# A change to a kernel

A Trainium2 kernel in raw Bass for eight cores. Each change is traced through the code before it is run; then its result is given, and at the end why.

## The inputs

From the reference program:

~~~python
kernel_name = 'mk_conv_seq_d1_conv_nchw128_f72050'
_drawn_inputs = setup_inputs
def setup_inputs(seed: int = 0):
    np.random.seed(seed)
    _w = jnp.asarray
    def _rec_inputs():
        import jax
        import jax.numpy as jnp
        _gk = jax.random.key(seed)
        x = -0.0003957 + 1 * jax.random.normal(jax.random.fold_in(_gk, 1), (32, 128, 56, 56), jnp.float32)
        return x
    x = _rec_inputs()
    def _L0_conv_setup():
        import jax, jax.numpy as jnp
        import numpy as np
        WL_W = 8
        WL_A = 8
        EPS = 1e-05
        def _quant_ste(x, bits):
            n = float(2 ** (bits - 1) - 1)
            s = jnp.max(jnp.abs(x)) + 1e-12
            xq = jnp.round(x / s * n) / n * s
            return x + jax.lax.stop_gradient(xq - x)
        def _qconv(x, w):
            xq = _quant_ste(x, WL_A)
            wq = _quant_ste(w, WL_W)
            return jax.lax.conv_general_dilated(xq, wq, window_strides=(1, 1), padding=((1, 1), (1, 1)), dimension_numbers=('NCHW', 'OIHW', 'NCHW'))
        def _bn(x, gamma, beta):
            mean = jnp.mean(x, axis=(0, 2, 3), keepdims=True)
            var = jnp.var(x, axis=(0, 2, 3), keepdims=True)
            xn = (x - mean) * jax.lax.rsqrt(var + EPS)
            return xn * gamma[None, :, None, None] + beta[None, :, None, None]
        key = jax.random.key(seed)
        ks = jax.random.split(key, 3)
        B, C, H, W = (32, 128, 56, 56)
        return {'x': jax.random.normal(ks[0], (B, C, H, W), dtype=jnp.float32), 'w1': jax.random.normal(ks[1], (C, C, 3, 3), dtype=jnp.float32) * 0.05, 'gamma1': jnp.ones((C,), dtype=jnp.float32), 'beta1': jnp.zeros((C,), dtype=jnp.float32), 'w2': jax.random.normal(ks[2], (C, C, 3, 3), dtype=jnp.float32) * 0.05, 'gamma2': jnp.ones((C,), dtype=jnp.float32), 'beta2': jnp.zeros((C,), dtype=jnp.float32)}
    _L0_conv_all = _L0_conv_setup()
    _L0_conv_in = {k: v for k, v in _L0_conv_all.items() if k in ('w1', 'gamma1', 'beta1', 'w2', 'gamma2', 'beta2', )}
    del _L0_conv_all
    return {
        "x": x,
        "L0_conv_w1": _L0_conv_in["w1"],
        "L0_conv_gamma1": _L0_conv_in["gamma1"],
        "L0_conv_beta1": _L0_conv_in["beta1"],
        "L0_conv_w2": _L0_conv_in["w2"],
        "L0_conv_gamma2": _L0_conv_in["gamma2"],
        "L0_conv_beta2": _L0_conv_in["beta2"],
    }
def setup_inputs(seed=0):
    import zlib
    import numpy as np
    out = dict(_drawn_inputs(seed))
    spreads = {'L0_conv_gamma1': (1.0, 0.2),
     'L0_conv_beta1': (0.0, 0.1),
     'L0_conv_gamma2': (1.0, 0.2),
     'L0_conv_beta2': (0.0, 0.1)}
    factors = {}
    for name, (base, spread) in spreads.items():
        noise = np.random.default_rng([zlib.crc32(name.encode()), seed]).standard_normal(out[name].shape)
        drawn = base * np.exp(spread * noise) if base else spread * noise
        out[name] = jnp.asarray(drawn.astype(out[name].dtype))
    for name, factor in factors.items():
        out[name] = (out[name] * factor).astype(out[name].dtype)
    return out
~~~

## The kernel

This version passes the check below. Parts that the changes do not touch are left out, as marked.

~~~python
from contextlib import ExitStack
import numpy as np
import concourse.bass as bass
from concourse import mybir
ALU = mybir.AluOpType
ACT = mybir.ActivationFunctionType
AX = mybir.AxisListType
F32 = mybir.dt.float32
F16 = mybir.dt.float16
U16 = mybir.dt.uint16
CORES = 8
P = 128
B, H, W = 32, 56, 56
HW = H * W
# ... lines 15 to 20 left out
OC = P // CORES
LEVELS = 127.0
MAGIC = 12582912.0
RAISED = 128
TINY = 1e-12
EPS = 1e-5
SUBNORMAL = 2.0 ** -24
LOWEST = -3.0e38
SLOTS = 14
PAIRS = H // 2
CH = 4
# ... lines 32 to 38 stand in the diff
FIRST_COLS = ((0, 0, CP + 1), (0, CP + 1, 2 * CP + 1), (1, 0, 2 * CP + 1))
BV, BH = 4, 2
POS = BV * BH
DX = BH + 2
N2 = (H // BV) * (W // BH)
TAILS, TAIL = 3, 4
YB = HW // N2
# ... lines 46 to 52 stand in the diff
    return (B - SLOTS + p) % SLOTS
def place_at(r):
    return (B - SLOTS + r) % B
def loads_b(p):
    return (B - SLOTS + p) // SLOTS + 1
def plan_c():
    slot = [slot_b(place_at(r)) for r in range(SLOTS)] + [SLOTS]
    count = [loads_b(B - 1 - (slot_b(B - 1) - j) % SLOTS) for j in range(SLOTS)] + [2]
    y2_slot, x_slot, after, loads, x_after = [], [], {}, {SLOTS: 2}, []
    for r in range(B):
        j = slot[r]
        if r % YB == 2:
            y2_slot.append(j)
        elif len(slot) < B:
            count[j] += 2 if len(slot) == SLOTS + 1 else 1
            after[len(slot)], loads[len(slot)] = r, count[j]
            slot.append(j)
        elif len(x_slot) < YPARTS:
# ... lines 71 to 77 left out
def build_program(nc):
# ... lines 79 to 92 left out
    with ExitStack() as ctx:
        def sb(name, shape, dt):
            return ctx.enter_context(nc.sbuf_tensor(name, shape, dt))
        def sem(name):
            return ctx.enter_context(nc.semaphore(name))
        ring = sb("ring", [P, SLOTS + 1, HW], F32)
        q = sb("q", [P, 2, HP, QP], F16)
        u = sb("u", [P, 2, PAIRS // 2, QP], F16)
        used = [0]
        def small(floats, dt=F32):
            used[0] += floats
            here = ring[:, SLOTS, used[0] - floats:used[0]]
            return here if dt == F32 else here.bitcast(dt)
        shared = small(2 * 6 * CN2).rearrange("p (g k n) -> p g k n", g=2, k=6)
        v12 = small(PAIRS // 2 * W2 + W2, F16).rearrange("p (h r b) -> p h r b", h=2, b=W2)
        v12_odd = small((CP + 1) * W2, F16).rearrange("p (f r b) -> p f r b", f=2, b=W2)
        KEPT = used[0]
        sets = small(2 * CH * 2 * 6 + B - TAILS + TAILS * TAIL)
# ... lines 111 to 117 stand in the diff
        g21, g01 = (early[:, (10 + 3 * k) * P:(13 + 3 * k) * P] for k in range(2))
        w2_raw = ring[:, SLOTS, 6 * CN2:6 * CN2 + 9 * P]
        w_own = early[:, 16 * P:16 * P + 9 * OC].rearrange("p (t o) -> p t o", t=9)
        w1_t = sb("w1_t", [P, 23, P], F16)
        ODD_ROW, SHARED_ROW = 10, 20
        w2_t = sb("w2_t", [P, 3, DX, BH, OC], F16)
        x_early = w1_t[:].rearrange("p k o -> p (k o)").bitcast(F32)[:, 0:XE * N2]
        u_room = u[:].rearrange("p n h w -> p (n h w)").bitcast(F32)
        same_place, same, own_place = u_room[:, 0:P + 3 * POS], u_room[:, 0:P], u_room[:, P:P + 3 * POS]
# ... lines 127 to 133 stand in the diff
        w_part = sb("w_part", [P, 2], F32)
        w_range = sb("w_range", [P, 2], F32)
        w_steps = sb("w_steps", [P, 2], F32)
        total = sb("total", [P, 2], F32)
# ... lines 138 to 149 stand in the diff
        SPARE = 6
        x_loaded = [sem(f"x_loaded{j}") for j in range(SLOTS + 1)]
        tail_loaded = [[sem(f"tail{m}_loaded{k}") for k in range(TAIL - 1)] for m in range(TAILS)]
        stored = [sem(f"stored{j}") for j in range(SLOTS)]
        early_loaded = sem("early_loaded")
        own_loaded = [sem(f"own_loaded{k}") for k in range(YPARTS)]
        out_stored = sem("out_stored")
        w_loaded = [sem(f"w_loaded{k}") for k in range(3)]
        par_loaded = [sem(f"par_loaded{k}") for k in range(3)]
        cleared = sem("cleared")
# ... lines 160 to 167 stand in the diff
        w_ready = sem("w_ready")
        rate_ready = sem("rate_ready")
        q_ready = sem("q_ready")
        v12_ready = sem("v12_ready")
        v12_odd_ready = sem("v12_odd_ready")
        first_ready = sem("first_ready")
        u_ready = sem("u_ready")
        shared_done = sem("shared_done")
        own_done = sem("own_done")
        shared_out = sem("shared_out")
        summed = sem("summed")
        combined = sem("combined")
        counted = sem("counted")
# ... lines 181 to 185 left out
        var_ready = sem("var_ready")
        rooted = sem("rooted")
# ... lines 188 to 191 left out
        step = sem("step")
        block = ctx.enter_context(nc.Block())
        def y2_at(r):
            return ring[:, Y2_SLOT[r // YB], (r % YB) * N2:(r % YB + 1) * N2]
        def piece_y2(piece):
            k, lo, n = piece
            r = k * YB + lo
            if r >= B - Y2_BANKS:
                return psum[:, r % Y2_BANKS:r % Y2_BANKS + n, 0:N2]
            return ring[:, Y2_SLOT[k], lo * N2:(lo + n) * N2].rearrange("p (n c) -> p n c", n=n)
        def piece_x(piece):
            k, lo, n = piece
            if k == 0 and lo < XE:
                return x_early[:, lo * N2:(lo + n) * N2]
            return ring[:, X_SLOT[k], lo * N2:(lo + n) * N2]
# ... lines 207 to 209 left out
        def pixels_in(p, lo, hi):
            return ring[:, slot_b(p), lo * W:hi * W].rearrange("p (h k b) -> p h k b", k=2, b=W2)
        def sums_of(r, e):
            return ring[:, SLOT_C[r], :].rearrange("p (e k i b) -> p e k i b", e=2, k=2, i=PAIRS)[:, e]
# ... lines 214 to 219 left out
        def half_free(p, h):
            return (p - 1) * CH + 2 * h + 2
        def odd_free(f):
            p, c = NESTED[f - 2]
            return p * CH + c + 1
        @block.sync
        def _(sp):
            for a in range(B):
# ... lines 228 to 230 left out
                elif j == SLOTS - 1:
                    sp.wait_ge(w_ready, 1 + BH)
                if a < B - TAILS:
                    sp.dma_start(ring[:, j, :], x_d[:, a, :]).then_inc(x_loaded[j], 16)
                else:
                    for k in range(TAIL):
                        part = slice(k * HW // TAIL, (k + 1) * HW // TAIL)
                        done = x_loaded[j] if k == TAIL - 1 else tail_loaded[a - B + TAILS][k]
                        sp.dma_start(ring[:, j, part], x_d[:, a, part]).then_inc(done, 16)
            def next_x(p):
                j = slot_b(p)
                sp.wait_ge(stored[j], (p // SLOTS + 1) * 16)
                sp.wait_ge(aggregated, p + 1)
                sp.dma_start(ring[:, j, :], x_d[:, image_at(p + SLOTS), :]).then_inc(x_loaded[j], 16)
            for p in range(B - SLOTS):
                sp.wait_ge(combined, (p + 1) * CH)
                sp.dma_start(y1_d[:, p, :], ring[:, slot_b(p), :]).then_inc(stored[slot_b(p)], 16)
# ... lines 248 to 250 left out
            sp.wait_ge(shared_done, B * CH)
            sp.dma_start(ident, diagonal).then_inc(ident_loaded, 16)
            sp.dma_start(same_place, same_channel).then_inc(par_loaded[2], 16)
            sp.wait_ge(own_done, B * CH)
            sp.dma_start(x_early, x_own[:, 0:XE * N2]).then_inc(early_loaded, 16)
            sp.wait_ge(combined, B * CH)
            sp.dma_start(ring[:, SLOTS, 0:KEPT], y1_d[:, place_at(SLOTS), 0:KEPT]).then_inc(x_loaded[SLOTS], 16)
            sp.wait_ge(aggregated, B)
            sp.dma_start(ring[:, SLOTS, KEPT:HW], y1_d[:, place_at(SLOTS), KEPT:HW]).then_inc(x_loaded[SLOTS], 16)
            for r in range(SLOTS + 1, B):
                j = SLOT_C[r]
                if r == SLOTS + 1:
                    sp.wait_ge(odd_rows_read, AFTER_C[r] + 1)
                    sp.dma_start(ring[:, j, HW // 2:HW], y1_d[:, place_at(r), HW // 2:HW]).then_inc(x_loaded[j], 16)
                    sp.wait_ge(even_rows_read, AFTER_C[r] + 1)
                    sp.dma_start(ring[:, j, 0:HW // 2], y1_d[:, place_at(r), 0:HW // 2]).then_inc(x_loaded[j], 16)
# ... lines 267 to 269 left out
                sp.dma_start(ring[:, j, :], y1_d[:, place_at(r), :]).then_inc(x_loaded[j], 16)
            for k in range(YPARTS):
                sp.wait_ge(even_rows_read, X_AFTER[k] + 1)
                sp.wait_ge(odd_rows_read, X_AFTER[k] + 1)
                lo = XE * N2 if k == 0 else 0
                sp.dma_start(ring[:, X_SLOT[k], lo:HW], x_own[:, k * HW + lo:(k + 1) * HW]).then_inc(own_loaded[k], 16)
            for n, (k, lo, images) in enumerate(PIECES_D):
                sp.wait_ge(relu_done, n + 1)
                at = k * HW + lo * N2
                sp.dma_start(out[:, at:at + images * N2], piece_x(PIECES_D[n])).then_inc(out_stored, 16)
            sp.wait_ge(out_stored, len(PIECES_D) * 16)
        @block.gpsimd
# ... lines 282 to 288 stand in the diff
                                        rows[:, :, HELD:HELD + W2], ALU.add).then_inc(v12_ready, 1)
            def add_cols_odd(p, c):
                f = NESTED.index((p, c))
                if f >= 2:
                    pool.wait_ge(shared_done, odd_free(f))
                rows = q[:, p % 2, 2 * c * CP + 1:2 * (c + 1) * CP + 2:2, :]
                nc.gpsimd.tensor_tensor(v12_odd[:, f % 2], rows[:, :, 0:W2], rows[:, :, HELD:HELD + W2],
                                        ALU.add).then_inc(v12_odd_ready, 1)
            for k, (h, lo, hi) in enumerate(FIRST_COLS):
                pool.wait_ge(first_ready, k + 1)
                add_cols(0, h, lo, hi)
            for g in range(B * CH):
                p, c = divmod(g, CH)
                pool.wait_ge(shared_out, g + 1)
                here = shared[:, g % 2]
                rows = 2 if (p, c) in NESTED else 1
                nc.gpsimd.tensor_tensor(here[:, 0:2 * rows].rearrange("p (r k) n -> p r k n", k=2),
                                        here[:, 2:4].rearrange("p (r k) n -> p r k n", r=1).broadcast_to([P, rows, 2, CN2]),
                                        here[:, 4:4 + rows].rearrange("p (r k) n -> p r k n", k=1).broadcast_to([P, rows, 2, CN2]),
                                        ALU.add).then_inc(summed, 1)
                if c % 2 == 1 and p + 1 < B:
                    h = c // 2
                    pool.wait_ge(q_ready, halves_before(p + 1)[0] + h + 1)
                    pool.wait_ge(shared_done, half_free(p + 1, h))
# ... lines 313 to 339 stand in the diff
                        crossed = lines[:, :, 0:2 * HELD].rearrange("p i (k b) -> p k i b", k=2)[:, ::-1, :, 0:W2]
                        return pe.matmul(out, weights, crossed, start=start, stop=stop)
                    both = lines[:, :, kx // 2:kx // 2 + W].rearrange("p i (k b) -> p k i b", k=2)
                    return pe.matmul(out, weights, both, start=start, stop=stop)
                def rows(c, d):
                    first = 2 * c * CP + d
                    return q[:, p % 2, first:first + 2 * CP - 1:2, :]
                for c in range(CH):
                    g = p * CH + c
                    half, at = c // 2, (c % 2) * CP
                    if p == 0 and c < len(FIRST):
                        pe.wait_ge(first_ready, c + 1)
                        pe.wait_ge(u_ready, c + 1)
                    elif p > 0:
# ... lines 354 to 358 left out
                    if g >= 2:
                        pe.wait_ge(shared_out, g - 1)
                    for kx in range(3):
                        taps_of(shared_psum[:, g % 2, 0:2], w1_t[:, SHARED_ROW + kx, :],
                                u[:, half, at:at + CP, :], kx, kx == 0, kx == 2)
                    if p == 0 and c < len(FIRST):
                        pe.wait_ge(v12_ready, c + 1)
                    elif p > 0 and c % 2 == 0:
                        pe.wait_ge(v12_ready, added + c // 2 + 1)
                    for k in range(2):
                        mm = pe.matmul(shared_psum[:, g % 2, 2], w1_t[:, 5 * k + 1, :],
                                       v12[:, half, at + k:at + k + CP, :], start=(k == 0), stop=(k == 1))
                    if (p, c) in NESTED:
                        f = NESTED.index((p, c))
                        pe.wait_ge(v12_odd_ready, f + 1)
                        for k in range(2):
                            mm = pe.matmul(shared_psum[:, g % 2, 3], w1_t[:, ODD_ROW + 5 * k + 1, :],
                                           v12_odd[:, f % 2, k:k + CP, :], start=(k == 0), stop=(k == 1))
                    mm.then_inc(shared_done, 1)
                    if g >= 2:
                        pe.wait_ge(combined, g - 1)
                    for row in range(2):
                        if row == 0 or (p, c) in NESTED:
                            for col in range(2):
                                bank = own_psum[:, g % 2, 2 * row + 1 - col]
                                for n, (weight, at_col) in enumerate((((0, 0), (3, 2)), ((4, 1), (2, 3)))[col]):
                                    for k in range(2):
                                        mm = pe.matmul(bank, w1_t[:, ODD_ROW * row + 5 * k + weight, :],
                                                       rows(c, row + 2 * k)[:, :, AT_COL[at_col]:AT_COL[at_col] + W2],
                                                       start=(n == 0 and k == 0), stop=(n == 1 and k == 1))
                        else:
                            for k in range(2):
                                for kx in range(3):
# ... lines 392 to 400 stand in the diff
                    pe.wait_ge(y2_out, r - Y2_BANKS + 1)
                pe.wait_ge(even_rows_read, r + 1)
                pe.wait_ge(odd_rows_read, r + 1)
                for ky in range(3):
                    for dx in range(DX):
                        for row in range(BV):
                            first = row + ky
                            mm = pe.matmul(psum[32 * row:32 * row + 32, r % Y2_BANKS, 0:N2],
                                           w2_t[:, ky, dx, :, :].rearrange("p k o -> p (k o)"),
                                           q[:, r % 2, first:first + H - BV + 1:BV, Z_COL[dx]:Z_COL[dx] + W2],
# ... lines 411 to 414 left out
            pe.matmul(psum[:, SPARE, 0:3 * POS], same, spread, start=True, stop=True).then_inc(mixed, 1)
        @block.scalar
        def _(act):
            act.dma_start(w_raw, w1).then_inc(w_loaded[0], 16)
            act.dma_start(pars[:], par).then_inc(par_loaded[0], 16)
            act.dma_start(ident, diagonal).then_inc(ident_loaded, 16)
# ... lines 421 to 424 left out
            nc.scalar.activation(v("sink"), v("magic"), ACT.Sqrt)
            nc.scalar.activation(w_raw, w_raw, ACT.Identity, bias=v("magic"), scale=w_steps[:, 0:1]).then_inc(w_scaled, 1)
            act.wait_ge(w_loaded[2], 16)
            act.wait_ge(w_rate, 2)
            nc.scalar.activation(w_own, w_own, ACT.Identity, bias=v("magic"),
                                 scale=w_steps[:, 1:2]).then_inc(w_scaled, 1)
            def quantize(p, h):
                lo, hi = HALVES[h]
                if h == 0 and p >= SLOTS:
                    act.wait_ge(x_loaded[slot_b(p)], 16 * loads_b(p))
                if h == 0 and p >= 2:
# ... lines 436 to 441 stand in the diff
            for p in range(B):
                for c in range(CH):
                    g = p * CH + c
                    act.wait_ge(shared_done, g + 1)
                    if g >= 2:
                        act.wait_ge(combined, g - 1)
                    parts = 4 if (p, c) in NESTED else 3
                    nc.scalar.copy(shared[:, g % 2, 2:2 + parts], shared_psum[:, g % 2, 0:parts]).then_inc(shared_out, 1)
                    if p == 0 and c == 0:
# ... lines 451 to 456 stand in the diff
            for r in range(B):
                if r >= SLOTS:
                    act.wait_ge(x_loaded[SLOT_C[r]], 16 * LOADS_C[r])
                if r >= 2:
                    act.wait_ge(y2_done, r - 1)
                nc.scalar.activation(z_rows_of(r, 0), sums_of(r, 0), ACT.Relu,
                                     bias=v("z_bias"), scale=v("z_scale")).then_inc(even_rows_read, 1)
            act.wait_ge(var_ready, 2)
            nc.scalar.activation(v("root"), v("var_eps"), ACT.Sqrt).then_inc(rooted, 1)
            act.wait_ge(rate_ready, 3)
            for n, piece in enumerate(PIECES_D):
                act.wait_ge(sum_done, n + 1)
                here = piece_x(piece)
                nc.scalar.activation(here, here, ACT.Relu, bias=v("shift2")).then_inc(relu_done, 1)
        @block.vector
        def _(dve):
            links = [0]
            def link_later(op):
                links[0] += 1
                op.then_inc(step, 1)
            def link(op):
                link_later(op)
                dve.wait_ge(step, links[0])
            nc.vector.memset(v("magic"), MAGIC)
# ... lines 481 to 496 stand in the diff
                        lambda: nc.vector.reciprocal(rate, rng),
                        lambda: nc.vector.tensor_scalar(rate, rate, LEVELS, None, ALU.mult).then_inc(w_rate, 1))
            w_range_of(0, w_raw.rearrange("p t o -> p (t o)"))
            dve.wait_ge(par_loaded[0], 16)
            dve.wait_ge(par_loaded[1], 16)
            link(nc.vector.tensor_scalar(v("ge_zero"), pars[:, 0:1], 0.0, None, ALU.is_ge))
            link(nc.vector.tensor_scalar(v("sign1"), v("ge_zero"), 2.0, -1.0, ALU.mult, ALU.add))
            link(nc.vector.tensor_tensor(v("gamma1_abs"), pars[:, 0:1], v("sign1"), ALU.mult))
            link(nc.vector.tensor_scalar(sign_rows, sign_rows, 0.0, None, ALU.is_ge))
            link(nc.vector.tensor_scalar(sign_rows, sign_rows, 2.0, -1.0, ALU.mult, ALU.add))
            def w_rate_of(n):
                add_tiny, invert, times_levels = w_steps_of(n)
                link(add_tiny())
                link(invert())
                times_levels()
            w_rate_of(0)
            def round_w2(k):
                nc.vector.tensor_scalar(w2_t[:, :, k:k + 3, k, :], w_own.rearrange("p (y x) o -> p y x o", y=3),
                                        MAGIC, None, ALU.subtract).then_inc(w_ready, 1)
            def find_range(a):
                dve.wait_ge(x_loaded[a % SLOTS], 16 * (a // SLOTS + 1))
                nc.vector.tensor_reduce(x_max[:, a:a + 1], ring[:, a % SLOTS, :], AX.X, ALU.max,
                                        apply_absolute_value=True).then_inc(range_found, 1)
# ... lines 520 to 523 left out
            link(nc.vector.scalar_tensor_tensor(w_raw, w_raw, MAGIC,
                                                sign_rows.rearrange("p (t o) -> p t o", t=1).broadcast_to([P, 9, P]),
                                                ALU.subtract, ALU.mult))
            taps = w_raw.rearrange("p (y x) o -> p y (x o)", y=3)
            products = w1_t[:].rearrange("p k o -> p (k o)")
            nc.vector.tensor_tensor(g21, taps[:, 2], taps[:, 1], ALU.subtract)
            link(nc.vector.tensor_tensor(g01, taps[:, 0], taps[:, 1], ALU.subtract))
            for k, h in enumerate((taps[:, 0], g21, g01, taps[:, 2])):
                at = 5 * k * P
                nc.vector.tensor_copy(products[:, at:at + 3 * P], h)
                nc.vector.tensor_tensor(products[:, at + 3 * P:at + 4 * P], h[:, 2 * P:3 * P], h[:, P:2 * P], ALU.subtract)
                nc.vector.tensor_tensor(products[:, at + 4 * P:at + 5 * P], h[:, 0:P], h[:, P:2 * P], ALU.subtract)
            nc.vector.tensor_copy(products[:, SHARED_ROW * P:], taps[:, 1]).then_inc(w_ready, 1)
# ... lines 537 to 540 left out
            for k in range(BH):
                round_w2(k)
            for a in range(EARLY, B - TAILS):
                find_range(a)
            for m in range(TAILS):
                j = (B - TAILS + m) % SLOTS
                for k in range(TAIL):
                    if k < TAIL - 1:
                        dve.wait_ge(tail_loaded[m][k], 16)
                    else:
                        dve.wait_ge(x_loaded[j], 16 * loads_b(SLOTS - TAILS + m))
                    at = B - TAILS + m * TAIL + k
# ... lines 553 to 565 stand in the diff
                        lambda: nc.vector.tensor_tensor(v("unit_gamma"), v("unit"), gamma, ALU.mult))
            def add_rows(p, h, lo, hi):
                first = PAIRS * h + 1
                nc.vector.tensor_tensor(u[:, h, lo:hi, :],
                                        q[:, p % 2, first + 2 * lo:first + 2 * hi - 1:2, :],
                                        q[:, p % 2, first + 1 + 2 * lo:first + 2 * hi:2, :], ALU.add).then_inc(u_ready, 1)
            def add_half(p, h):
                dve.wait_ge(q_ready, halves_before(p)[0] + h + 1)
                dve.wait_ge(shared_done, half_free(p, h))
                add_rows(p, h, 0, PAIRS // 2)
            def round_first(k):
                lo, hi = FIRST[k]
                nc.vector.tensor_scalar(pixels(0, lo, hi), pixels_in(0, lo, hi), v("x_steps"), float(RAISED),
                                        ALU.mult, ALU.add).then_inc(first_ready, 1)
                dve.wait_ge(first_ready, k + 1)
                add_rows(0, *FIRST_PAIRS[k])
            def y1_chunk(g):
                p, c = divmod(g, CH)
                return ring[:, slot_b(p), :].rearrange("p (x c n) -> p x c n", x=4, c=CH)[:, :, c, :]
            def combine(g):
                dve.wait_ge(own_done, g + 1)
                dve.wait_ge(summed, g + 1)
                nc.vector.tensor_tensor_reduce(y1_chunk(g), own_psum[:, g % 2], shared[:, g % 2, 0:4],
                                               1.0, LOWEST, ALU.add, ALU.max, tops[:, g:g + 1]).then_inc(combined, 1)
            def count(g):
                p, c = divmod(g, CH)
                dve.wait_ge(combined, g + 1)
                for e in range(2):
                    op = nc.vector.bn_stats(stats[:, p % 2, 2 * c + e, :], y1_chunk(g)[:, 2 * e:2 * e + 2, :])
                op.then_inc(counted, 1)
# ... lines 596 to 619 stand in the diff
            dve.wait_ge(rate_ready, 1)
            dve.wait_ge(cleared, 1)
            round_first(0)
            round_first(1)
# ... lines 624 to 636 stand in the diff
                        aggregate_others()
                if c % 2 == 1 and p + 1 < B:
# ... lines 639 to 658 stand in the diff
                    dve.wait_ge(odd_rows_read, r + 3)
                nc.vector.tensor_copy(y2_at(r), psum[:, r % Y2_BANKS, 0:N2]).then_inc(y2_out, 1)
            def count2(r):
                dve.wait_ge(y2_done, r + 1)
                return nc.vector.bn_stats(stats2[:, r, :], psum[:, r % Y2_BANKS, 0:N2])
            def z_odd(r):
                if r >= SLOTS:
                    dve.wait_ge(x_loaded[SLOT_C[r]], 16 * LOADS_C[r])
                if r >= 2:
                    dve.wait_ge(y2_done, r - 1)
                nc.vector.tensor_scalar(z_rows_of(r, 1), sums_of(r, 1), v("z_scale"), v("z_bias"),
                                        ALU.mult, ALU.add).then_inc(odd_rows_read, 1)
            dve.wait_ge(rate_ready, 2)
            for r in range(B):
                z_odd(r)
                if r > 1:
                    count2(r - 2)
# ... lines 676 to 682 stand in the diff
            dve.wait_ge(par_loaded[2], 16)
            nc.vector.tensor_tensor(spread.rearrange("p (k s) -> p k s", s=3), own_place.rearrange("p (k s) -> p k s", s=3),
                                    part2[:].rearrange("p (k s) -> p k s", k=1).broadcast_to([P, POS, 3]),
# ... lines 686 to 692 stand in the diff
                    dve.wait_ge(early_loaded, 16)
                elif lo == (XE if k == 0 else 0):
                    dve.wait_ge(own_loaded[k], 16)
                here = piece_x((k, lo, images)).rearrange("p (n c) -> p n c", n=images)
                nc.vector.scalar_tensor_tensor(here, piece_y2((k, lo, images)), v("scale2"), here,
                                               ALU.mult, ALU.add).then_inc(sum_done, 1)
                if (k, lo) == (0, 0):
                    shift_of(1, pars[:, 3:4]).then_inc(rate_ready, 1)
def kernel(x, L0_conv_w1, L0_conv_gamma1, L0_conv_beta1, L0_conv_w2, L0_conv_gamma2, L0_conv_beta2):
    import concourse.bacc as bacc
# ... lines 703 to 708 left out
    gamma1_rows = np.ascontiguousarray(np.broadcast_to(gamma1, (P, P)))
# ... lines 710 to 714 left out
    for core in range(CORES):
        own = slice(core * OC, (core + 1) * OC)
        x_own = x[order, own].reshape(B, OC, H // BV, BV, W // BH, BH).transpose(3, 5, 1, 0, 2, 4).reshape(P, B * N2)
# ... lines 718 to 725 left out
    parts = [res.results[core]["out"].reshape(BV, BH, OC, B, H // BV, W // BH).transpose(3, 2, 4, 0, 5, 1)
             .reshape(B, OC, H, W) for core in range(CORES)]
    return np.concatenate(parts, axis=1)[np.argsort(order)]
~~~

## The check

Each version is built for the chip and then run in the instruction-level simulator with its race detector on. The run must end, and the outputs must be finite and agree with the reference within bounds. A version can fail by a data race, a semaphore race, a deadlock, NaN or inf, wrong values, a read of memory that it has not written, or a refusal by the build. The simulator fills memory that was never written with NaN and refuses most reads of bytes that still belong to an earlier tile.

## Change 1, to the kernel above

~~~diff
--- before.py
+++ after.py
@@ -32,7 +32,9 @@
 CP = PAIRS // CH
 CN = CP * W
 CN2 = CP * W2
-NESTED = [(p, c) for p in range(1, B) for c in (0, 2)]
+NESTED = [(p, c) for p in range(1, B) for c in (0, 2) if (p, c) != (B - 1, 2)]
+BY_ACT = (0, 1)
+COUNTED = B * CH - len(BY_ACT)
 HALVES = ((0, 30), (30, H))
 FIRST = ((0, 16), (16, 30), (30, H))
 FIRST_PAIRS = ((0, 0, CP), (0, CP, 2 * CP), (1, 0, 2 * CP))
@@ -46,7 +48,8 @@
 XE = 3
 YPARTS = B // YB
 UNITS = 4
-WARM, WARM_FROM = 2, B - TAILS + TAILS * TAIL - 7
+PIECES_A = B - TAILS + TAILS * TAIL
+WARM_A = ((11, 18), (5, 5), (4, 5), (3, 5), (2, 5), (1, 5), (0, 3))
 def image_at(p):
     return (B - SLOTS + p) % B
 def slot_b(p):
@@ -111,7 +114,11 @@
         stats = sets[:, 0:2 * CH * 2 * 6].rearrange("p (m c s) -> p m c s", m=2, s=6)
         x_max = sets[:, 2 * CH * 2 * 6:]
         others = sets[:, 2 * CH * 2 * 6:2 * CH * 2 * 6 + 3]
-        last_sets = sets[:, CH * 2 * 6:2 * CH * 2 * 6 + 3]
+        LAST = (CH + len(BY_ACT)) * 2 * 6 - 3 * len(BY_ACT)
+        last_sets = sets[:, LAST:2 * CH * 2 * 6 + 3]
+        free = 2 * CH * 2 * 6 + 3
+        sums = sets[:, free:free + 2 * len(BY_ACT)]
+        squares = sets[:, free + 2 * len(BY_ACT):free + 3 * len(BY_ACT)]
         early = ring[:, SLOTS - 1, :]
         w_raw = early[:, 0:9 * P].rearrange("p (t o) -> p t o", t=9)
         sign_rows = early[:, 9 * P:10 * P]
@@ -127,7 +134,7 @@
         spread = u_room[:, P + 3 * POS:P + 6 * POS]
         stats2 = u_room[:, P + 6 * POS:P + 6 * POS + 6 * B].rearrange("p (b s) -> p b s", s=6)
         fold_room = u_room[:, P + 6 * POS + 6 * B:4 * P + 6 * POS + 6 * B]
-        ident, ones, spots = (fold_room[:, k * P:(k + 1) * P] for k in range(3))
+        ident = fold_room[:, 0:P]
         triples = sb("triples", [P, B, 3], F32)
         tops = sb("tops", [P, B * CH], F32)
         pars = sb("pars", [P, 4], F32)
@@ -138,12 +145,12 @@
         part2 = sb("part2", [P, 3], F32)
         total2 = sb("total2", [P, 2], F32)
         names = ("ge_zero", "sign1", "gamma1_abs", "unit", "unit2", "unit_gamma", "var", "var_eps", "root", "r",
-                 "rr", "scale1", "scale2", "minus_mean", "shift1", "shift2", "top", "z_unit", "z_scale", "z_bias", "magic", "raised", "x_part",
-                 "z_part", "x_range", "z_range", "x_steps", "above", "sink")
+                 "rr", "scale1", "shift1", "scale2", "minus_mean", "shift2", "top", "z_unit", "z_scale", "z_bias", "magic", "raised", "x_part",
+                 "z_part", "x_range", "z_range", "x_step", "x_steps", "above", "half", "minus_pivot", "sink")
         numbers = sb("numbers", [P, len(names)], F32)
-        def v(name):
+        def v(name, count=1):
             k = names.index(name)
-            return numbers[:, k:k + 1]
+            return numbers[:, k:k + count]
         psum = ctx.enter_context(nc.psum_tensor("psum", [P, 8, 512], F32))
         own_psum, shared_psum = (psum[:, 4 * k:4 * k + 4, :].rearrange("p (g b) (k n) -> p g (b k) n", g=2, k=2)
                                  [:, :, :, 0:CN2] for k in range(2))
@@ -160,8 +167,11 @@
         edge_cleared = sem("edge_cleared")
         range_found = sem("range_found")
         ident_loaded = sem("ident_loaded")
-        ones_ready = sem("ones_ready")
-        spots_ready = sem("spots_ready")
+        part_ready = sem("part_ready")
+        pivot_ready = sem("pivot_ready")
+        measured = sem("measured")
+        squared = sem("squared")
+        set_ready = sem("set_ready")
         folded = sem("folded")
         w_rate = sem("w_rate")
         w_scaled = sem("w_scaled")
@@ -282,7 +292,6 @@
         def _(pool):
             nc.gpsimd.memset(q[:].rearrange("p n h w -> p (n h w)").bitcast(U16), RAISED).then_inc(cleared, 1)
             nc.gpsimd.memset(w2_t[:].rearrange("p y x k o -> p (y x k o)").bitcast(F32), 0.0).then_inc(cleared, 1)
-            nc.gpsimd.memset(ones, 1.0).then_inc(ones_ready, 1)
             def add_cols(p, h, lo, hi):
                 rows = q[:, p % 2, PAIRS * h + 2 * lo:PAIRS * h + 2 * hi - 1:2, :]
                 nc.gpsimd.tensor_tensor(v12[:, h, lo:hi, :], rows[:, :, 0:W2],
@@ -313,27 +322,44 @@
                     add_cols(p + 1, h, 0, PAIRS // 2 + 1)
                     if (p + 1, c - 1) in NESTED:
                         add_cols_odd(p + 1, c - 1)
-            pool.wait_ge(shared_done, B * CH)
-            nc.gpsimd.memset(ones, 1.0).then_inc(ones_ready, 1)
+            pool.wait_ge(measured, len(BY_ACT))
+            for k in range(len(BY_ACT)):
+                own_set = last_sets[:, 3 * k:3 * k + 3]
+                first, second = sums[:, k:k + 1], sums[:, len(BY_ACT) + k:len(BY_ACT) + k + 1]
+                nc.gpsimd.tensor_tensor(squares[:, k:k + 1], first, first, ALU.mult).then_inc(squared, 1)
+                nc.gpsimd.tensor_scalar(own_set[:, 1:2], first, 1.0 / (2 * CN), triples[:, 0, 1:2],
+                                        ALU.mult, ALU.add).then_inc(set_ready, 1)
+                pool.wait_ge(squared, k + 1)
+                nc.gpsimd.tensor_scalar(own_set[:, 2:3], squares[:, k:k + 1], -1.0 / (2 * CN), second,
+                                        ALU.mult, ALU.add).then_inc(set_ready, 1)
             pool.wait_ge(own_done, B * CH)
             nc.gpsimd.memset(q[:, :, 0:HP:HP - 1, :], 0.0).then_inc(edge_cleared, 1)
             nc.gpsimd.memset(q[:, :, 1:1 + H, 0:QP:QP - 1], 0.0).then_inc(edge_cleared, 1)
         @block.tensor
         def _(pe):
             def fold(k):
-                pe.wait_ge(spots_ready, k + 1)
-                pe.matmul(psum[:, SPARE, 0:P], ones, spots, start=True, stop=True).then_inc(folded, 1)
-            pe.wait_ge(ones_ready, 1)
+                part = (w_part[:, 0:1], w_part[:, 1:2], v("x_part"), v("z_part"))[k]
+                pe.wait_ge(ident_loaded, 16 * (1 + k // 3))
+                pe.wait_ge(part_ready, k + 1)
+                pe.matmul(psum[:, SPARE, 0:P], part.broadcast_to([P, P]), ident, start=True, stop=True).then_inc(folded, 1)
             fold(0)
             fold(1)
             pe.wait_ge(w_ready, 1)
             pe.wait_ge(cleared, 1)
-            for piece in range(WARM_FROM, B - TAILS + TAILS * TAIL):
-                pe.wait_ge(range_found, piece)
-                for _ in range(WARM):
-                    pe.matmul(psum[:, SPARE, 0:CN], w1_t[:, 0, :], w1_t[:].rearrange("p k o -> p (k o)")[:, 0:CN],
-                              start=True, stop=True)
+            def stay_warm(count):
+                flat = w2_t[:].rearrange("p y x k o -> p (y x k o)")
+                for _ in range(count):
+                    pe.matmul(psum[:, SPARE, 0:3 * P], flat[:, 0:P], flat, start=True, stop=True)
+            pe.wait_ge(w_ready, 1 + BH)
+            for left, count in WARM_A:
+                pe.wait_ge(range_found, PIECES_A - left)
+                stay_warm(count)
             fold(2)
+            stay_warm(6)
+            pe.wait_ge(rate_ready, 1)
+            stay_warm(4)
+            pe.wait_ge(first_ready, 1)
+            stay_warm(1)
             for p in range(B):
                 def taps_of(out, weights, lines, kx, start, stop):
                     if kx == 1:
@@ -392,9 +418,20 @@
                                     mm = taps_of(own_psum[:, g % 2, 2:4], w1_t[:, ODD_ROW + 5 * k + kx, :],
                                                  rows(c, 1 + 2 * k), kx, k == 0 and kx == 0, k == 1 and kx == 2)
                     mm.then_inc(own_done, 1)
+            pe.wait_ge(shared_out, B * CH)
+            stay_warm(6)
             pe.wait_ge(combined, B * CH)
-            pe.wait_ge(ones_ready, 2)
+            stay_warm(5)
+            pe.wait_ge(counted, COUNTED)
+            stay_warm(3)
+            pe.wait_ge(var_ready, 1)
+            stay_warm(3)
+            pe.wait_ge(rooted, 1)
+            stay_warm(5)
             fold(3)
+            stay_warm(5)
+            pe.wait_ge(rate_ready, 2)
+            stay_warm(8)
             pe.wait_ge(edge_cleared, 2)
             for r in range(B):
                 if r >= Y2_BANKS:
@@ -436,6 +473,14 @@
                     act.wait_ge(own_done, (p - 1) * CH)
                 nc.scalar.activation(pixels(p, lo, hi), pixels_in(p, lo, hi), ACT.Identity,
                                      bias=v("raised"), scale=v("x_steps")).then_inc(q_ready, 1)
+            def measure(c, n):
+                p, k = B - 1, BY_ACT.index(c)
+                act.wait_ge(combined, p * CH + c + 1)
+                sums_of_y1 = ring[:, slot_b(p), :].rearrange("p (x c n) -> p x c n", x=4, c=CH)[:, :, c, :]
+                idle = q[:, (B - 2) % 2].rearrange("p h w -> p (h w)").bitcast(F32)[:, 2 * n * CN:2 * (n + 1) * CN]
+                at = n * len(BY_ACT) + k
+                return nc.scalar.activation(idle.rearrange("p (x n) -> p x n", x=4), sums_of_y1, (ACT.Identity, ACT.Square)[n],
+                                            bias=v("minus_pivot"), accum_out=sums[:, at:at + 1])
             act.wait_ge(cleared, 2)
             act.wait_ge(rate_ready, 1)
             quantize(1, 0)
@@ -451,6 +496,14 @@
                         quantize(1, 1)
                     elif p > 0 and c < 2 and p + 1 < B:
                         quantize(p + 1, c)
+                    elif p == B - 1 and c == 1:
+                        act.wait_ge(own_done, (B - 1) * CH)
+                        act.wait_ge(pivot_ready, 1)
+                        measure(0, 0)
+                    elif p == B - 1 and c == 2:
+                        measure(1, 0)
+            measure(0, 1).then_inc(measured, 1)
+            measure(1, 1).then_inc(measured, 1)
             act.wait_ge(var_ready, 1)
             nc.scalar.activation(v("root"), v("var_eps"), ACT.Sqrt).then_inc(rooted, 1)
             act.wait_ge(rate_ready, 2)
@@ -481,16 +534,14 @@
             nc.vector.memset(v("raised"), RAISED)
             nc.vector.memset(part2[:], 1.0)
             link(nc.vector.memset(triples[:], 1.0))
-            def max_of_all(k, whole, part, meanwhile=lambda: None):
-                dve.wait_ge(ident_loaded, 16 * (1 + k // 3))
-                nc.vector.tensor_scalar(spots, ident, part, None, ALU.mult).then_inc(spots_ready, 1)
-                meanwhile()
+            def max_of_all(k, whole):
                 dve.wait_ge(folded, k + 1)
                 link(nc.vector.tensor_reduce(whole, psum[:, SPARE, 0:P], AX.X, ALU.max))
             def w_range_of(n, weights):
                 dve.wait_ge(w_loaded[n], 16)
-                link(nc.vector.tensor_reduce(w_part[:, n:n + 1], weights, AX.X, ALU.max, apply_absolute_value=True))
-                max_of_all(n, w_range[:, n:n + 1], w_part[:, n:n + 1])
+                nc.vector.tensor_reduce(w_part[:, n:n + 1], weights, AX.X, ALU.max,
+                                        apply_absolute_value=True).then_inc(part_ready, 1)
+                max_of_all(n, w_range[:, n:n + 1])
             def w_steps_of(n):
                 rng, rate = w_range[:, n:n + 1], w_steps[:, n:n + 1]
                 return (lambda: nc.vector.tensor_scalar(rng, rng, TINY, None, ALU.add),
@@ -553,13 +604,12 @@
                     nc.vector.tensor_reduce(x_max[:, at:at + 1], ring[:, j, k * HW // TAIL:(k + 1) * HW // TAIL],
                                             AX.X, ALU.max, apply_absolute_value=True).then_inc(range_found, 1)
             dve.wait_ge(range_found, B - TAILS + TAILS * TAIL)
-            link(nc.vector.tensor_reduce(v("x_part"), x_max, AX.X, ALU.max))
-            max_of_all(2, v("x_range"), v("x_part"))
-            link(nc.vector.tensor_scalar(v("x_range"), v("x_range"), TINY, None, ALU.add))
-            link(nc.vector.reciprocal(v("x_steps"), v("x_range")))
-            nc.vector.tensor_scalar(v("x_steps"), v("x_steps"), LEVELS, None, ALU.mult).then_inc(rate_ready, 1)
-            def unit_steps(n, gamma, x_rng):
-                return (lambda: nc.vector.tensor_scalar(v("unit"), x_rng, 1.0 / (LEVELS * SUBNORMAL), None, ALU.mult),
+            nc.vector.tensor_reduce(v("x_part"), x_max, AX.X, ALU.max).then_inc(part_ready, 1)
+            max_of_all(2, v("x_range"))
+            link(nc.vector.tensor_scalar(v("x_step"), v("x_range"), TINY, 1.0 / LEVELS, ALU.add, ALU.mult))
+            nc.vector.reciprocal(v("x_steps"), v("x_step")).then_inc(rate_ready, 1)
+            def unit_steps(n, gamma, x_rng, levels):
+                return (lambda: nc.vector.tensor_scalar(v("unit"), x_rng, 1.0 / (levels * SUBNORMAL), None, ALU.mult),
                         lambda: nc.vector.tensor_scalar(v("unit"), v("unit"), w_range[:, n:n + 1], 1.0 / LEVELS,
                                                         ALU.mult, ALU.mult),
                         lambda: nc.vector.tensor_tensor(v("unit2"), v("unit"), v("unit"), ALU.mult),
@@ -596,24 +646,22 @@
             def aggregate_others():
                 dve.wait_ge(aggregated, B - 1)
                 nc.vector.memset(others[:, 0:1], float((B - 1) * HW))
+                for k in range(len(BY_ACT)):
+                    nc.vector.memset(last_sets[:, 3 * k:3 * k + 1], float(2 * CN))
                 link(nc.vector.bn_aggr(others[:, 1:3], triples[:, 0:B - 1, :].rearrange("p b s -> p (b s)")))
                 link_later(nc.vector.tensor_scalar(others[:, 2:3], others[:, 2:3], float((B - 1) * HW), None, ALU.mult))
             def aggregate(p):
                 dve.wait_ge(counted, (p + 1) * CH)
                 nc.vector.bn_aggr(triples[:, p, 1:3],
                                   stats[:, p % 2].rearrange("p c s -> p (c s)")).then_inc(aggregated, 1)
-            def scale_of(n, mean, var):
+            def scale2_of(mean, var):
                 nc.vector.tensor_scalar(v("var_eps"), var, v("unit2"), EPS, ALU.mult, ALU.add).then_inc(var_ready, 1)
                 link_later(nc.vector.tensor_scalar(v("minus_mean"), mean, -1.0, None, ALU.mult))
-                if n == 0:
-                    link(nc.vector.tensor_reduce(v("top"), tops[:], AX.X, ALU.max))
-                    link_later(nc.vector.tensor_tensor(v("above"), v("top"), mean, ALU.subtract))
-                dve.wait_ge(rooted, n + 1)
+                dve.wait_ge(rooted, 2)
                 link(nc.vector.reciprocal(v("r"), v("root")))
-                link(nc.vector.tensor_scalar(v("rr"), v("r"), v("r"), v("var_eps"), ALU.mult, ALU.mult))
-                link(nc.vector.tensor_scalar(v("rr"), v("rr"), -0.5, 1.5, ALU.mult, ALU.add))
-                link(nc.vector.tensor_scalar(v(f"scale{n + 1}"), v("r"), v("rr"), v("unit_gamma"),
-                                             ALU.mult, ALU.mult))
+                link_later(nc.vector.tensor_scalar(v("rr"), v("r"), v("r"), v("var_eps"), ALU.mult, ALU.mult))
+                link(nc.vector.tensor_scalar(v("half"), v("r"), v("unit_gamma"), -0.5, ALU.mult, ALU.mult))
+                link(nc.vector.tensor_scalar(v("scale2"), v("rr"), 3.0, v("half"), ALU.subtract, ALU.mult))
             def shift_of(n, beta):
                 return nc.vector.tensor_scalar(v(f"shift{n + 1}"), v("minus_mean"), v(f"scale{n + 1}"), beta,
                                                ALU.mult, ALU.add)
@@ -624,13 +672,11 @@
             round_first(2)
             for g in range(B * CH):
                 p, c = divmod(g, CH)
-                if g >= B * CH - 2:
+                combine(g)
+                if g >= B * CH - CH + len(BY_ACT):
+                    count(g)
+                elif 0 < g <= B * CH - CH:
                     count(g - 1)
-                    combine(g)
-                else:
-                    combine(g)
-                    if g > 0:
-                        count(g - 1)
                 if c == 1 and p > 0:
                     aggregate(p - 1)
                     if p == B - 1:
@@ -639,20 +685,30 @@
                     add_half(p + 1, c // 2)
                 if c == 0 and UNITS <= p < UNITS + 4:
                     dve.wait_ge(step, links[0])
-                    link_later(unit_steps(0, v("gamma1_abs"), v("x_range"))[p - UNITS]())
-            count(B * CH - 1)
-            dve.wait_ge(counted, B * CH)
+                    if p == UNITS:
+                        nc.vector.tensor_scalar(v("minus_pivot"), triples[:, 0, 1:2], -1.0, None, ALU.mult).then_inc(pivot_ready, 1)
+                    link_later(unit_steps(0, v("gamma1_abs"), v("x_step"), 1.0)[p - UNITS]())
+            dve.wait_ge(counted, COUNTED)
             dve.wait_ge(step, links[0])
+            dve.wait_ge(set_ready, 2 * len(BY_ACT))
             nc.vector.bn_aggr(total[:], last_sets).then_inc(aggregated, 1)
             dve.wait_ge(aggregated, B)
-            scale_of(0, total[:, 0:1], total[:, 1:2])
-            link(nc.vector.tensor_scalar(v("z_part"), v("above"), v("scale1"), pars[:, 1:2], ALU.mult, ALU.add))
-            max_of_all(3, v("z_range"), v("z_part"), lambda: link_later(shift_of(0, pars[:, 1:2])))
+            mean = total[:, 0:1]
+            nc.vector.tensor_scalar(v("var_eps"), total[:, 1:2], v("unit2"), EPS, ALU.mult, ALU.add).then_inc(var_ready, 1)
+            link_later(nc.vector.tensor_scalar(v("minus_mean"), mean, -1.0, None, ALU.mult))
+            link(nc.vector.tensor_reduce(v("top"), tops[:], AX.X, ALU.max))
+            link_later(nc.vector.tensor_tensor(v("above"), v("top"), mean, ALU.subtract))
+            dve.wait_ge(rooted, 1)
+            link(nc.vector.reciprocal(v("r"), v("root")))
+            link_later(nc.vector.tensor_scalar(v("rr"), v("r"), v("r"), v("var_eps"), ALU.mult, ALU.mult))
+            link(nc.vector.tensor_scalar(v("half"), v("r"), v("unit_gamma"), -0.5, ALU.mult, ALU.mult))
+            link(nc.vector.tensor_scalar(v("scale1"), v("rr"), 3.0, v("half"), ALU.subtract, ALU.mult))
+            nc.vector.tensor_scalar(v("z_part"), v("above"), v("scale1"), pars[:, 1:2], ALU.mult, ALU.add).then_inc(part_ready, 1)
+            link_later(shift_of(0, pars[:, 1:2]))
+            max_of_all(3, v("z_range"))
             link(nc.vector.tensor_scalar(v("z_range"), v("z_range"), 0.0, TINY, ALU.max, ALU.add))
             link(nc.vector.reciprocal(v("z_unit"), v("z_range")))
-            link(nc.vector.tensor_scalar(v("z_scale"), v("scale1"), v("z_unit"), LEVELS, ALU.mult, ALU.mult))
-            nc.vector.tensor_scalar(v("z_bias"), v("shift1"), v("z_unit"), LEVELS,
-                                    ALU.mult, ALU.mult).then_inc(rate_ready, 1)
+            nc.vector.tensor_scalar(v("z_scale", 2), v("scale1", 2), v("z_unit"), LEVELS, ALU.mult, ALU.mult).then_inc(rate_ready, 1)
             def take_out(r):
                 if r % YB == 0:
                     dve.wait_ge(even_rows_read, r + 3)
@@ -676,7 +732,7 @@
                     if r - 2 < B - Y2_BANKS:
                         take_out(r - 2)
             count2(B - 2)
-            for unit_step in unit_steps(1, pars[:, 2:3], v("z_range")):
+            for unit_step in unit_steps(1, pars[:, 2:3], v("z_range"), LEVELS):
                 link(unit_step())
             link(count2(B - 1))
             link(nc.vector.bn_aggr(part2[:, 1:3], stats2.rearrange("p b s -> p (b s)")))
@@ -686,7 +742,7 @@
                                     ALU.mult).then_inc(spread_ready, 1)
             dve.wait_ge(mixed, 1)
             link(nc.vector.bn_aggr(total2[:], psum[:, SPARE, 0:3 * POS]))
-            scale_of(1, total2[:, 0:1], total2[:, 1:2])
+            scale2_of(total2[:, 0:1], total2[:, 1:2])
             dve.wait_ge(y2_out, B - Y2_BANKS)
             for k, lo, images in PIECES_D:
                 if (k, lo) == (0, 0):
~~~

### Trace

1. The diff, hunk by hunk.
 - `NESTED` loses (31, 2); `BY_ACT = (0, 1)`, `COUNTED = 126`.
 - `WARM_A` replaces `WARM`/`WARM_FROM`; `PIECES_A` = 29 + 12 = 41.
 - `last_sets` moves; `sums` and `squares` are new in `sets`. `ident` stays; `ones` and `spots` go.
 - `names` is reordered; `v` takes a count.
 - New semaphores: `part_ready`, `pivot_ready`, `measured`, `squared`, `set_ready`.
 - Pool loses the `ones` memsets and builds two statistic sets.
 - PE: `fold` takes a broadcast part as weights, with `stay_warm` matmuls into bank 6.
 - ACT: `measure` writes into `q` and accumulates into `sums`.
 - DVE: `x_step`, the counting order, the `scale1` chain and a two-column `z_scale`.

2. Layout of `sets`. `stats` takes 2·4·2·6 = 96 floats and `x_max` 41, so `sets` has 137. `LAST` = (4+2)·12 − 6 = 66, so `last_sets` is 66:99, 33 floats or 11 triples. Floats 66:72 are the two ACT sets. Floats 72:96 are the stats of p = 31 (31 % 2 = 1, base 48), chunks 2 and 3: 48 + 24 = 72. Floats 96:99 are `others`. `sums` is 99:103 and `squares` 103:105, inside 137. One `bn_stats` gives 6 floats, two triples, so 24 floats are 8 triples; 8 + 2 + 1 = 11. The sizes agree.

3. Do floats 66:72 overlap live stats? They lie in m = 1, chunk 1 (60:72), last written for p = 29 and read by `aggregate(29)`. Image 31 counts only chunks 2 and 3. `aggregate_others` runs at g = 125 after `wait_ge(aggregated, B - 1)`, which includes `aggregate(30)` and therefore 29. The memsets of floats 66 and 69 are safe. Pool writes 67:69 and 70:72 after `measured`. ACT reaches `measure` only after `combined` ≥ 125, and `measured` requires `pivot_ready`; neither names `aggregate(29)` directly. That read ran at g = 121 and its completion raised `aggregated` to 30. Image 31's first measure is issued by ACT after `combined` ≥ 125, from combine(124), which DVE issues after g = 121. At g = 123, `count(122)` and at g = 124, `count(123)` do not wait on `aggregated`. DVE is a strict FIFO queue, and completion of the later combine follows. The second `measured` needs combine(125) as well. The `sums` bytes were `x_max`, read before `x_part` and long finished.

4. Count order. For 0 < g ≤ 124, `count(g - 1)` runs, covering 0..123. For g = 126 and 127, `count(g)` runs. The total is 126 = `COUNTED`. `aggregate(30)` at g = 125 waits `counted` ≥ 124, which is met by count(123). For p < 30, `aggregate(p)` waits (p+1)·4 ≤ count g = 4p+5 gives counts through 4p+4; good. Is `count(126)` ordered with writes to chunk 1 of `stats` m = 1? Chunk 2 is 72:84 and chunk 3 is 84:96, disjoint from Pool's writes. `COUNTED` is awaited by DVE and PE only. The left-out SP lines may use `aggregated`, whose total is unchanged.

5. `aggregate_others` links with `link`, which waits step ≥ links[0]. Its two new memsets are not linked, and are read by the final `bn_aggr`. The later `link(bn_aggr(others...))` is waited, and it completes after the memsets in the engine's order. Before the final `bn_aggr`, `dve.wait_ge(step, links[0])` covers the same prefix as the existing unlinked memset of `others[:, 0:1]`. This closes.

6. The statistics. Each chunk has 4 × CN2 values: CP = 7, W2 = 28, CN2 = 196, CN = 392, so 784 = 2·CN. ACT computes y − pivot and its sum S1, then Square gives S2. Pool: mean = S1/784 + `triples[:, 0, 1:2]`; the third entry is S2 − S1²/784 = count·variance. The `others` triple is likewise (count, mean, count·var). The pivot is the mean of image 0 and `minus_pivot` its negation. In `sums`, `at = n*2 + k`: Identity at k, Square at 2 + k. Pool reads `second` at `2 + k`. All match.

7. `squares[:, k]` is a self-product; Pool waits `squared` ≥ k + 1 before reading it. For k = 1, Pool's first op precedes the wait and touches only column 1. Pool writes float 67 or 70 with pointer scalar `triples[:, 0, 1:2]`, written at aggregate(0). DVE read it for the pivot at g = 16, and `pivot_ready` orders it through ACT to Pool. DVE waits `set_ready` ≥ 4. `second` is read as a pointer scalar in SBUF, legal on Pool. ACT's accumulator writes: the identity results complete before the increments on the later ACT Square ops, in a strict FIFO. `measured` ≥ 2 covers all four.

8. When is the pivot read? At g with c = 0, p = 4: `aggregate(0)` ran at g = 5, and at g = 125 `aggregated` ≥ 31 is waited. At g = 16 only `dve.wait_ge(step, links[0])` stands directly before the read of `triples[:, 0, 1:2]`. `aggregate(0)` increments `aggregated`, not `step`. Is there a wait between them? `next_x` on SP waits `aggregated`, not DVE. However `count` waits `combined` ≥ g+1: at g = 6, `count(5)` waits combined 6, an op issued at g = 5 before `aggregate(0)`; at g = 7, `count(6)` waits combine(6), issued after `aggregate(0)`. A completed later op on the strict FIFO queue implies the earlier one completed. By g = 16 the write has landed.

9. ACT's scratch. `idle` uses q[:, 30 % 2 = 0] as F32, columns 2·n·392 : 2(n+1)·392, so 0:784 for n = 0 and 784:1568 for n = 1. One q image has HP × QP fp16 elements. QP and HP are in left-out lines, but pixels 56 + 2 by at least 58 give 3364 fp16 = 1682 floats ≥ 1568. Is image 30's q still read? PE own reads end at `own_done` ≥ 124, waited before measure. PE shared taps read `u`. Pool's `add_cols` for image 30 read q[0]; their `v12_ready` was awaited by PE before the shared matmuls of image 30. DVE's `add_rows` is similar through `u_ready`. `add_cols_odd(30, ·)` is awaited via `v12_odd_ready` by PE. All precede own_done 124.
 Two measures write the same scratch columns, both on ACT in order with no wait. Outputs are never read; same-engine write after write in a FIFO queue.
 Afterwards Pool memsets q edges after `measured` ≥ 2, so ordered. DVE's `z_odd(0)` writes q[0] after `set_ready`, hence ordered. ACT's z writes follow in order.

10. Could the stale or reinterpreted scratch give a bad value? Phase C rewrites interior pixels and Pool clears all edges: rows 0 and HP−1, columns 0 and QP−1 of rows 1..56. With W2 = 28 and QP = 2·HELD, HELD ≥ 29, so QP = 58 leaves two padding columns, in phase C those at 0 and 57. The existing clear was enough for q holding the raised edge value. Scratch in the interior is overwritten. `z_rows_of` lines are left out, but they already had to replace every interior pixel of image 31's q and 30's. No spare columns exist if QP = 58.

11. `fold`. Weights `part.broadcast_to([P, P])` are F32 stationary with step 0; moving is `ident` F32. out[m, n] = Σ_k part[k]·ident[k, n] = part[n], so every row has all parts, and the max over X is right. Is a 0-step stationary allowed? The Trainium skill limits FWL's column step to -1,023..1,024 and non-fp32; fp32 does not use it. `ident_loaded` 16 then 32 for k = 3; SP issues the reload after `shared_done` ≥ 128. ACT's first load goes to room in `u`, read by folds 0..2; `ident` before was read by DVE `spots` at those times. `add_rows` first writes `u` after `rate_ready`, after fold(2). Fine. Exactness: fp32 products with 1.0 and sums of zero, as with `ones` before.
 At fold(3), could NaN sit in `ident`? It is a full load. `same_place` loads are elsewhere. The reload overwrites `u`, whose last PE reads are shared taps, waited.

12. `part_ready` counts: w0, w1, x, z give 1..4, each DVE in order. `w_range_of(n)` now lacks `link` after the part, and only PE reads it. For fold(1), the DVE reduce of `w_part` column 1 comes after max_of_all(0). PSUM bank 6: fold(1) overwrites after DVE's read because part_ready 2 is issued later behind a link. For fold(2), `stay_warm` writes precede it on PE, and `max_of_all(1)` finished before `w_ready` 3, since round_w2 follows. After fold(2), PE issues `stay_warm(6)` immediately, writing bank 6 columns 0:384 with no wait. DVE reads `psum[:, SPARE, 0:P]` after `folded` ≥ 3. Does anything separate them?

13. `folded` fires at fold(2)'s completion, and DVE then reduces bank 6. The PE queue continues with six matmuls into the same bank, the same columns 0:128. No wait lies between `fold(2)` and `stay_warm(6)`. The next PE wait is `rate_ready` ≥ 1, after those six. Thus the read of `x_range` and the writes are unordered. The same stands at fold(3) followed by `stay_warm(5)`, with `max_of_all(3)` reading. SPARE = 6 is the index in both, and `psum` is one tensor.

14. Would the values survive? They would be replaced by w2 sums, and the Trainium skill states that a PE write and a VectorE access of one bank and quadrant at once collide. Other `stay_warm` uses: bank 6 is also part of `shared_psum` (banks 4..7), g % 2 = 1, slots 0..1. `stay_warm(6)` after `shared_out` ≥ 128 is ordered with ACT's copies. The one after `first_ready` precedes shared matmuls on PE.

15. The remainder. `z_scale` and `z_bias` are adjacent, as are `scale1` and `shift1`. `shift1` is `link_later`ed and precedes two links in `max_of_all(3)`, so it has landed. (rr − 3)·(−½·r·γ) equals the Newton form r(1.5 − 0.5·rr)γ. The `half` chain links `rr` as well. With `x_step` including 1/LEVELS, `unit` uses levels 1.0; consistent.

16. Weighing. Layout, counts and arithmetic hold. The first fault met is in the hand-over of bank 6 after fold(2): PE's `stay_warm(6)` writes what DVE reads for `x_range`, with no semaphore between, on every schedule. The detector should report it before values are compared; fold(3) repeats it.

Verdict before the run: it fails with a data race (chance of passing: 4 in 100).

### Result

The version failed with a data race.

~~~text
PsumBankConflict: PSUM bank conflict (core 0): DVE READ(psum) and the earlier PE WRITE(psum) both use PSUM bank 6, partitions 0-31, and nothing orders them: the earlier instruction is PE instruction #55 and engine DVE is only synchronized with PE instructions through #49.
Prior Instruction I-968 :  PE Matmult out=[dt.float32@psum_set+3072:[[4096, 128], [1, 384]]] in=[dt.float16@w2_t_set:[[384, 128], [1, 384]], dt.float16@w2_t_set:[[384, 128], [1, 128]]] start_tensor_calc=True stop_tensor_calc=True tile_size=(128, 128) tile_position=(0, 0) 
Current Instruction I-6621 : DVE TensorReduce wait:S[folded]>=3 out=[dt.float32@numbers_set+24:[[32, 128], [1, 1]]] in=[dt.float32@psum_set+3072:[[4096, 128], [1, 128]]] op=AluOpType.max axis=AxisListType.X  update:S[step]++1
Prior Instruction Traceback:
  File
~~~

## Trying a fix

Steps 12 and 13 found it. `fold(2)` is apparently PE #49, followed by the six matmuls of `stay_warm(6)`, through #55; DVE I-6621 waits only for `folded` >= 3. A repair must keep warm writes out of bank 6 while DVE reads, after `fold(3)` too. Bank 7 does so without delaying PE.

~~~diff
--- before.py
+++ after.py
@@ -350,5 +350,5 @@
                 flat = w2_t[:].rearrange("p y x k o -> p (y x k o)")
                 for _ in range(count):
-                    pe.matmul(psum[:, SPARE, 0:3 * P], flat[:, 0:P], flat, start=True, stop=True)
+                    pe.matmul(psum[:, SPARE + 1, 0:3 * P], flat[:, 0:P], flat, start=True, stop=True)
             pe.wait_ge(w_ready, 1 + BH)
             for left, count in WARM_A:
~~~

Every warm matmul now writes bank 7, while both folds and their DVE reads keep bank 6. The early warm writes precede the first shared matmuls on PE; the late ones follow `shared_out` >= 128, so ACT has finished reading bank 7. The 384 columns fit one bank. The remaining risk is a fault hidden behind the first: the accumulator outputs of `measure`, its scratch in `q`, or a left-out line. The counts and orders printed appear to close. Chance of passing: 85 in 100.

The patched version failed with a data race.

~~~text
RaceCondition: Single-core race (core 0)
WRITE(q) without proper synchronization with prior op WRITE(q) which is Activation instruction #198, but this WRITE is only synchronized with Activation instructions through #197.
Prior Instruction I-6339 : ACT Activation wait:S[combined]>=125 out=[dt.float32@q_set:[[3364, 128], [1, 784]], dt.float32@ring_set+46999:[[47040, 128], [1, 1]]] in=[dt.float32@ring_set+21952:[[47040, 128], [784, 4], [1, 196]], dt.float32@numbers_set+30:[[32, 128], [1, 1]], 1, 0] func=ActivationFunctionType.Identity 
Current Instruction I-6344 : ACT Activation wait:S[combined]>=126 out=[dt.float32@q_set:[[3364, 128], [1, 784]], dt.float32@ring_set+47000:[[47040, 128], [1, 1]]] in=[dt.float32@ring_set+22148:[[47040, 128], [784, 4], [1, 196]], dt.float32@numbers_set+30:[[32, 128], [1, 1]], 1, 0] func=ActivationFunctionType.Identity 
~~~

### A second try, on top of the first

The bank 6 conflict is gone and a fault it hid now shows. Both printed instructions are Identity measures, I-6339 for chunk 0 (`combined` >= 125) and I-6344 for chunk 1 (`combined` >= 126). Each writes 784 floats from the start of `q`, because `idle` depends on `n` and not on `k`. The later one is ordered after Activation #197 only, and the earlier write is #198: ACT's queue order does not order them. The two Square measures share floats 784:1568 in the same way. Four separate float ranges need 3136 floats, and one image of `q` has 1682. So each second writer must wait for the first one's completion: every measure raises `measured`, ACT waits for 1 and 3, and Pool waits for all four.

~~~diff
--- before.py
+++ after.py
@@ -323,5 +323,5 @@
                     if (p + 1, c - 1) in NESTED:
                         add_cols_odd(p + 1, c - 1)
-            pool.wait_ge(measured, len(BY_ACT))
+            pool.wait_ge(measured, 2 * len(BY_ACT))
             for k in range(len(BY_ACT)):
                 own_set = last_sets[:, 3 * k:3 * k + 3]
@@ -480,6 +480,8 @@
                 idle = q[:, (B - 2) % 2].rearrange("p h w -> p (h w)").bitcast(F32)[:, 2 * n * CN:2 * (n + 1) * CN]
                 at = n * len(BY_ACT) + k
-                return nc.scalar.activation(idle.rearrange("p (x n) -> p x n", x=4), sums_of_y1, (ACT.Identity, ACT.Square)[n],
-                                            bias=v("minus_pivot"), accum_out=sums[:, at:at + 1])
+                if k > 0:
+                    act.wait_ge(measured, at)
+                nc.scalar.activation(idle.rearrange("p (x n) -> p x n", x=4), sums_of_y1, (ACT.Identity, ACT.Square)[n],
+                                     bias=v("minus_pivot"), accum_out=sums[:, at:at + 1]).then_inc(measured, 1)
             act.wait_ge(cleared, 2)
             act.wait_ge(rate_ready, 1)
@@ -503,6 +505,6 @@
                     elif p == B - 1 and c == 2:
                         measure(1, 0)
-            measure(0, 1).then_inc(measured, 1)
-            measure(1, 1).then_inc(measured, 1)
+            measure(0, 1)
+            measure(1, 1)
             act.wait_ge(var_ready, 1)
             nc.scalar.activation(v("root"), v("var_eps"), ACT.Sqrt).then_inc(rooted, 1)
~~~

ACT issues the measures with `at` = 0, 1, 2, 3, so the waits for 1 and 3 name increments already issued and cannot deadlock. The total is four, which is what Pool awaits, so it also covers both Identity sums. Later writes of `q` by Pool follow `measured`, those by ACT and DVE follow `set_ready` through `var_ready` and directly. What remains is a further hidden fault in the final aggregation or a left-out line. Chance of passing: 87 in 100.

The patched version passed the check.

The pass bears out bank 7 for the warm matmuls and order between measures sharing scratch; the patched version was not run on a chip. Together the patches cure both faults. The first try's "appear to close" was wrong: the printed lines already showed two unordered writes of the same scratch. The second try's "each second writer must wait" is false: 3136 fp16 elements fit the 3364 of one `q` image, so separate fp16 scratch ranges could also remove the overlap. The `fold(3)` hand-over and the wait for 3 were not tested alone.

## Why change 1 failed

The deciding rule for bank 6 comes from the first message: two engines may not use one PSUM bank on the same partitions with nothing ordering them.

The kernel before the change put its warming matmuls before `fold(2)`. The next PE write after it waited for `first_ready`, which DVE raised only after its reduction.

The second message gives the other rule: two ACT writes of the same bytes of `q` need an ordering too, and queue order did not count as one. Before the change no `measure` wrote there.

A chip would be exposed to the bank conflict: the Trainium skill's PSUM page says a TensorE write and a VectorE read in one bank and quadrant at once raise an error and can return wrong data. That harm was not run. For the scratch writes no wrong result on a chip is shown, since nothing reads those bytes before they are rewritten.

The trace in hindsight. The trace forecast the result rightly, and by the reported cause. Step 13 decided it: "No wait lies between `fold(2)` and `stay_warm(6)`".

Step 9 saw that two measures share scratch columns but let it pass as "same-engine write after write in a FIFO queue". The second run refused exactly that.

Step 15 is false in "precedes two links in `max_of_all(3)`": that function holds one `link`, whose wait already covers `shift1`.

Step 10's `QP` and `HELD` values rest on left-out lines, as does step 12's order around `w_range_of(1)`. Step 9's plane size rested on them too, but the second message bears it out: `q` holds 3364 floats per partition, 1682 for each image.

The second place named, `fold(3)` followed by `stay_warm(5)`, had the same fault, though no run reports it. The patched version keeps that order but writes bank 7, so it lacks the fault. The pass supports the statistics and the broadcast `fold` weights only under the simulator.

To carry over. When filler matmuls are added after a matmul whose result another engine reads from PSUM, check that they use a different bank (or at least a different quadrant of it), or that PE first waits for that reader to finish; the producer's own semaphore orders only what PE issued up to it. Check discarded outputs as well: the race detector asked for an ordering between two ACT writes of one scratch range although nothing reads them, so give such writes a wait or separate bytes.
